# A change to a kernel

A Trainium2 kernel in raw Bass. Each change is traced through the code before it is run; then its result is given, and at the end why.

## The inputs

The reference program's inputs, by name, type and shape:

~~~text
x: float32 [1250, 1024]
src: int32 [20000]
dst: int32 [20000]
L0_gnn_W: float32 [1024, 1024]
L0_gnn_a: float32 [1, 2048]
L0_mix_w_query_left: float32 [1024, 1024]
L0_mix_w_query_right: float32 [1024, 1024]
L0_mix_w_key: float32 [1024, 1024]
L0_mix_w_value: float32 [1024, 1024]
L0_ffn_gate_W: float32 [1024, 8]
L0_ffn_gate_b: float32 [8]
L0_ffn_expert_W: float32 [8, 1024, 1024]
L0_ffn_expert_b: float32 [8, 1024]
~~~

## The kernel

This version passes the check below. Parts that the changes do not touch are left out, as marked.

~~~python
from contextlib import ExitStack
import concourse.bass as bass
from concourse import mybir
def gps_layer(nc, x, src, dst, gnn_W, gnn_a, w_ql, w_qr, w_key, w_value, gate_W, gate_b, expert_W, expert_b, out):
    f32, f32r = mybir.dt.float32, mybir.dt.float32r
    f16, bf16 = mybir.dt.float16, mybir.dt.bfloat16
    i32, i16, u8 = mybir.dt.int32, mybir.dt.int16, mybir.dt.uint8
    ALU, ACT, AX = mybir.AluOpType, mybir.ActivationFunctionType, mybir.AxisListType
    P = 128
    N, D = x.shape
    E = src.shape[0]
    NE = expert_b.shape[0]
    NT = (N + P - 1) // P
    KB = D // P
    HALF = 512
    NH = D // HALF
    MB = HALF // P
    ROWS = [min(P, N - t * P) for t in range(NT)]
    EP = 125
    EC = E // EP
    assert EP * EC == E
    NB = 7
    GSH = 8
    GS = 1 << GSH
    NGR = (N + GS - 1) // GS
    NBK = NGR * NT
    NC = (E + NBK * (P - 1)) // P
    NC = (NC + 15) // 16 * 16
    TB = 2
    NTK = NC // TB
    NEG_SLOPE, GNN_EPS, LN_EPS, GATE_EPS, W_THRES, TOPK = 0.1, 1e-5, 1e-5, 1e-4, 0.1, 2
    NBLK = (TOPK * N + NE * P) // P
    NSLOT = NBLK + 2
    AT_ONCE = 3
    F32_MAX = 3.4028234e38
    QC = []
# ... lines 37 to 39 left out
    QW = max(w for _, w in QC)
    assert sum(w for _, w in QC) == N and N % 2 == 0
    base = (nc.sbuf_base + 31) // 32 * 32
    RING, BIG, ACC, RAW, QT, SMALL = 0, 16384, 36864, 47104, 49152, 52224
    ctx = ExitStack()
    with ctx:
        def at(name, word, shape, dt=f32):
            return nc.alloc_sbuf_tensor_at(name, shape, dt, offset=base + 4 * word)
        small_at = [SMALL]
        def small(name, shape, dt=f32):
            words = 1
            for s in shape[1:]:
                words *= s
            if dt == f16:
                words = (words + 1) // 2
            t = at(name, small_at[0], shape, dt)
            small_at[0] += (words + 7) // 8 * 8
            assert base + 4 * small_at[0] <= nc.sbuf_usable_end
            return t
        def sem(name):
            return ctx.enter_context(nc.semaphore(name))
# ... lines 61 to 67 left out
        UPPER = [sum(KB - i for i in range(m)) * P for m in range(KB)]
        NUP = UPPER[-1] + P
        LOWER = {}
# ... lines 71 to 73 left out
        NLOW = len(LOWER) * P
# ... lines 75 to 84 left out
        A = ACC
# ... lines 86 to 88 left out
        X = A + 6144
        qs = at("qs", X, [P, 3, QW])
        HR = 6
        HOT = X + 1664
# ... lines 93 to 95 left out
        CNT = A + 8960
# ... lines 97 to 106 left out
        TAIL = BIG + 2 * KB * N
# ... lines 108 to 110 left out
        off_i = at("off_i", TAIL + GS // 2 + NC, [P, P], i32)
        assert TAIL + GS // 2 + NC + P <= ACC and NC <= 2 * P
        run8 = at("run8", RING + 14336, [P, NBK, EC], u8)
        R1 = RING + 13312
        pos_i = at("pos_i", R1, [P, EC], i32)
        pos_f = at("pos_f", R1 + 160, [P, EC])
        part_f = at("part_f", R1 + 320, [P, EC])
        hi_i = at("hi_i", R1 + 480, [P, EC], i32)
        in8 = at("in8", QT, [P, NBK, EC], u8)
        HB = NT // 2
        place = at("place", QT + 2000, [P, HB, EC])
        bk_f = at("bk_f", QT + 2800, [P, EC], f16)
        iota_b = at("iota_b", QT + 2880, [P, NBK], f16)
        tab_0 = at("tab_0", QT, [P, NC], i32)
        tri = at("tri", RAW - 1024, [P, P])
        BS = 64
        assert NBK <= BS - NGR
        ends = at("ends", RAW - 896, [P, NGR, NT + 1])
        tot = at("tot", RAW - 832, [P, NBK])
        gb_i = at("gb_i", RAW - 768, [P, NBK], i32)
        gb_f = at("gb_f", RAW - 704, [P, NBK])
        gb_cum = at("gb_cum", RAW - 640, [P, NBK])
        place0 = at("place0", RAW - 576, [P, NBK])
# ... lines 134 to 137 left out
        ATT_N = NT * P
# ... lines 139 to 158 left out
        EX = BIG + 3 * KB * D
# ... lines 160 to 163 left out
        bias = at("bias", EX + 4 * D, [P, 2, D])
        assert EX + 6 * D <= RAW
        res = at("res", SMALL - D, [P, D])
        G = RAW
        def gate(name, shape, dt=f32):
            nonlocal G
            words = 1
            for d in shape[1:]:
                words *= d
            if dt in (f16, bf16):
                words = (words + 1) // 2
            t = at(name, G, shape, dt)
            G += (words + 7) // 8 * 8
            assert G <= SMALL - D
            return t
# ... lines 179 to 202 left out
        tokv = gate("tokv", [P, NT])
        tri2 = gate("tri2", [P, P])
        io16 = gate("io16", [P, P], f16)
        tok_r = gate("tok_r", [P, 2 * NT, P], f16)
        tok_c = gate("tok_c", [P, 2 * NT, NSLOT], f16)
        tok_s = gate("tok_s", [P, 2 * NT, NSLOT], bf16)
        tok_w = gate("tok_w", [P, 2 * NT, 3, NSLOT], bf16)
        w_part = gate("w_part", [P, 3, 2 * NT], bf16)
        w_rest = gate("w_rest", [P, 2 * NT])
        slot_f = gate("slot_f", [P, NSLOT])
        slot_e = gate("slot_e", [P, NSLOT])
        ident = small("ident", [P, P])
        ones = small("ones", [P, P])
# ... lines 216 to 226 left out
        SH = small_at[0]
        small_at[0] += 2 * EC
        addr_i = at("addr_i", SH, [P, EC], i32)
        val_i = at("val_i", SH + EC, [P, EC], i32)
        src_i = at("src_i", SH, [P, EC], i32)
        dst_i = at("dst_i", SH + EC, [P, EC], i32)
# ... lines 233 to 241 left out
        w_slot = small("w_slot", [P, NSLOT])
# ... lines 243 to 247 left out
        ps = ctx.enter_context(nc.psum_tensor("ps", [P, 8, HALF], f32))
        kv_d = nc.dram_tensor("kv_d", (D, D), f32).ap()
        mix_d = nc.dram_tensor("mix_d", (N, D), f32).ap()
        xn2_d = nc.dram_tensor("xn2_d", (N, D), f32).ap()
        h_d = nc.dram_tensor("h_d", (N, D), f32).ap()
        q_d = nc.dram_tensor("q_d", (D, N), f32).ap()
        al_d = nc.dram_tensor("al_d", (NT * P, 1), f32).ap()
        tab_d = nc.dram_tensor("tab_d", (P * NC, 1), i32).ap()
        def half(w, h):
            return w.rearrange("(k p) n -> p k n", p=P)[:, :, h * HALF:(h + 1) * HALF]
        CH = [half(w_value, 0), half(w_key, 0), half(w_key, 1), half(w_value, 1), half(w_key, 0), half(w_key, 1),
              half(gnn_W, 0), half(gnn_W, 1)]
        C_W, C_END = 6, 8
        NQ = 2 * KB
        def q_unit(i):
            return (w_ql, w_qr)[i % 2].rearrange("(k p) n -> p k n", p=P)[:, :, i // 2 * P:(i // 2 + 1) * P]
        UNITS = 4
        owner, first = [], {}
        def phase(name, owners):
            first[name] = len(owner)
            owner.extend(owners)
        G_PIECES = []
# ... lines 270 to 276 left out
        LOW_KEYS = list(LOWER)
        LOW_BANKS = [LOW_KEYS[i:i + 4] for i in range(0, len(LOW_KEYS), 4)]
# ... lines 279 to 297 left out
        def released(n):
            return (s_free_act if owner[n] == "act" else s_free_dve), owner[:n + 1].count(owner[n])
        def q_job(i, c):
            return first["Q"] + 3 * i + c
        def mix_job(t, h):
            return first["MIX"] + NH * t + h
        s_x = [sem(f"s_xt{t}") for t in range(NT)]
        s_raw = [sem(f"s_raw{i}") for i in range(2)]
        s_const, s_edges, s_a, s_gw = (sem(n) for n in ("s_const", "s_edges", "s_a", "s_gw"))
# ... lines 307 to 321 left out
        s_hhi, s_hlo = sem("s_hhi"), sem("s_hlo")
        s_hot, s_counted, s_cadd, s_cz = sem("s_hot"), sem("s_counted"), sem("s_cadd"), sem("s_cz")
        s_tz0, s_tz, s_scat, s_tabr = sem("s_tz0"), sem("s_tz"), sem("s_scat"), sem("s_tabr")
        s_off, s_offp, s_offi = sem("s_off"), sem("s_offp"), sem("s_offi")
        s_tri, s_tot, s_totp, s_pos = sem("s_tri"), sem("s_tot"), sem("s_totp"), sem("s_pos")
        s_z, s_e, s_att, s_atthi, s_attlo = sem("s_z"), sem("s_e"), sem("s_att"), sem("s_atthi"), sem("s_attlo")
        s_mx = [sem(f"s_mx{i}") for i in range(2)]
# ... lines 329 to 340 left out
        s_gx, s_tok, s_tr, s_lhi, s_llo, s_mm, s_ye = (sem(n) for n in (
            "s_gx", "s_tok", "s_tr", "s_lhi", "s_llo", "s_mm", "s_ye"))
        s_passed = sem("s_passed")
        s_row, s_put, s_res, s_sum2, s_sc = sem("s_row"), sem("s_put"), sem("s_res"), sem("s_sum2"), sem("s_sc")
# ... lines 345 to 349 left out
        GNN_END = gnn_job[NT - 1] + 3
        def tick_slots(j):
            per_job = 2
            return range(min(NTK, per_job * max(0, j - 2)), min(NTK, per_job * max(0, j - 1)))
        TICK_JOBS = 2 + (NTK + 1) // 2
        assert TICK_JOBS <= 3 * NQ + 2 * NH * 2
        @block.sync
        def _(sp):
            def load_unit(u):
                c, r = divmod(u, UNITS)
                if u >= 2:
                    sp.wait_ge(s_wlo, u - 1)
                sp.dma_start(w_raw[:, u % 2], CH[c][:, 2 * r:2 * r + 2, :]).then_inc(s_raw[u % 2], 16)
            for t in range(NT):
                sp.dma_start(acc[0:ROWS[t], t, :], x[t * P:t * P + ROWS[t], :]).then_inc(s_x[t], 16)
            sp.dma_start(src_i[0:EP, :], src.rearrange("(p c) -> p c", c=EC)).then_inc(s_edges, 16)
            sp.dma_start(dst_i[0:EP, :], dst.rearrange("(p c) -> p c", c=EC)).then_inc(s_edges, 16)
            sp.wait_ge(s_tz0, 1)
            sp.dma_start(tab_d.rearrange("(p c) o -> p (c o)", c=NC), tab_0[:, :]).then_inc(s_tz, 16)
            u = 0
            while u < 2 * UNITS + 2:
# ... lines 371 to 390 left out
            def load_q(i):
                sp.dma_start(q_in[i % 3][:, :, :], q_unit(i)).then_inc(s_q[i % 3], 16)
# ... lines 393 to 395 left out
            for h in range(NH):
# ... lines 397 to 400 left out
                if h == 0:
                    sp.wait_ge(s_scat, 16 * EC)
                    sp.dma_start(tab_i[:, :], tab_d.rearrange("(p c) o -> p (c o)", c=NC)).then_inc(s_tabr, 16)
            sp.wait_ge(s_alsum, 1)
            sp.dma_start(al_d.rearrange("(t p) o -> p (t o)", p=P), al[:, :], allow_slow_non_contiguous=True).then_inc(s_ald, 16)
            for s in s_kvs:
                sp.wait_ge(s, 16 * 2 * NH)
            def load_tile(t):
                i, w = NQ + t, ROWS[t]
                for c, (lo, n) in enumerate(QC):
                    if lo < t * P + w and t * P < lo + n:
                        sp.wait_ge(s_qs[c], 16 * KB)
                sp.dma_start(q_in[i % 3][:, :, 0:w], q_d.rearrange("(b p) n -> p b n", p=P)[:, :, t * P:t * P + w]).then_inc(s_q[i % 3], 16)
# ... lines 414 to 465 left out
            def load_expert(e, running=None):
                for k in range(KB):
                    if running is not None and k == AT_ONCE:
                        sp.wait_ge(s_gx, first_block[running] * 16 + 32)
                    if e >= 1:
                        sp.wait_ge(s_elo, KB * (e - 1) + k + 1)
                    sp.dma_start(e_raw[k][:, :], expert_W[e, k * P:(k + 1) * P, :]).then_inc(s_er[k], 16)
            def load_bias(e):
                sp.dma_start(bias[:, e % 2, :], expert_b[e:e + 1, :].partition_broadcast(P)).then_inc(s_bias[e % 2], 16)
            sp.wait_ge(s_x2, NT)
            sp.wait_ge(s_full, GNN_END)
# ... lines 477 to 482 left out
            for e in range(NE - 1):
                if e + 2 < NE:
                    load_expert(e + 2, running=e)
                if e >= 1:
                    sp.wait_ge(s_ye, first_block[e] * 2 + 2)
                    load_bias(e + 1)
            sp.wait_ge(s_sc, first_block[NE] * 16 + 16)
            sp.sem_inc(s_passed, 1)
            for i in range(2):
                sp.wait_ge(s_x2s[i], 16 * (NT // 2))
        @block.gpsimd
        def _(pool):
# ... lines 495 to 497 left out
            nc.gpsimd.affine_select(out=ident[:, :], in_=ident[:, :], compare_op=ALU.not_equal, fill=1.0,
                                    base=0, pattern=[[-1, P]], channel_multiplier=1).then_inc(s_const, 1)
            nc.gpsimd.iota(rank[:, :], [[-1, NE]], base=NE, channel_multiplier=0,
                           allow_small_or_imprecise_dtypes=True).then_inc(s_const, 1)
            nc.gpsimd.memset(tab_0[:, :], 0).then_inc(s_tz0, 1)
            nc.gpsimd.memset(hexp[:, :], -0.5).then_inc(s_pool, 1)
            nc.gpsimd.iota(iota_b[:, :], [[1, NBK]], base=0, channel_multiplier=0,
                           allow_small_or_imprecise_dtypes=True).then_inc(s_tri, 1)
            pool.wait_ge(s_full, NB)
            nc.gpsimd.memset(tri[:, :], 0.0).then_inc(s_pool, 1)
            pool.wait_ge(s_pool, 3)
            nc.gpsimd.affine_select(out=tri[:, :], in_=tri[:, :], compare_op=ALU.is_ge, fill=1.0,
                                    base=0, pattern=[[-1, P]], channel_multiplier=1).then_inc(s_tri, 1)
            nc.gpsimd.iota(chunk_no[:, :], [[P, 2]], base=0, channel_multiplier=1,
                           allow_small_or_imprecise_dtypes=True).then_inc(s_tri, 1)
            pool.wait_ge(s_tz, 16)
            pool.wait_ge(s_pos, 1)
            for j in range(EC):
                nc.gpsimd.indirect_dma_start(out=tab_d, out_offset=bass.IndirectOffsetOnAxis(ap=addr_i[0:EP, j:j + 1], axis=0),
                                             in_=val_i[0:EP, j:j + 1], in_offset=None).then_inc(s_scat, 16)
            nc.gpsimd.iota(iota_g[:, :], [[1, GS]], base=1, channel_multiplier=0,
                           allow_small_or_imprecise_dtypes=True).then_inc(s_cz, 1)
            pool.wait_ge(s_wlo, UNITS * C_END)
            pool.wait_ge(s_alsum, 1)
# ... lines 522 to 555 left out
            nc.gpsimd.affine_select(out=tri2[:, :], in_=tri2[:, :], compare_op=ALU.is_ge, fill=1.0,
                                    base=0, pattern=[[-1, P]], channel_multiplier=1).then_inc(s_tri2, 1)
            nc.gpsimd.iota(tok[:, :], [[P, NT]], base=0, channel_multiplier=1,
                           allow_small_or_imprecise_dtypes=True).then_inc(s_tri2, 1)
            nc.gpsimd.iota(io16[:, :], [[1, P]], base=0, channel_multiplier=0,
                           allow_small_or_imprecise_dtypes=True).then_inc(s_tri2, 1)
            pool.wait_ge(s_gate_used, NT)
            for k in range(KB):
# ... lines 564 to 569 left out
            first_block = [pool.value_load(bounds[0:1, e:e + 1], min_val=0, max_val=NBLK) for e in range(NE + 1)]
            def gather(i):
                nc.gpsimd.tensor_copy(tok_now[:, :], tok_of[:, bass.ds(i, 1)]).then_inc(s_tok, 1)
                pool.wait_ge(s_tok, i + 1)
                pool.sem_inc(s_passed, 1)
                nc.gpsimd.indirect_dma_start(out=gx[:, :], out_offset=None, in_=xn2_d,
                                             in_offset=bass.IndirectOffsetOnAxis(ap=tok_now[:, :], axis=0)).then_inc(s_gx, 16)
            gather(0)
            pool.wait_ge(s_tr, 2)
            gather(1)
            pool.wait_ge(s_wslot, 1)
            pool.dma_start(res[:, :], out[0:P, :]).then_inc(s_sc, 16)
            for e in range(NE):
                pool.wait_ge(s_sc, first_block[e] * 16 + 16)
                pool.sem_inc(s_passed, 1)
                with pool.Fori(first_block[e], first_block[e + 1]) as i:
                    nc.gpsimd.tensor_copy(row_now[:, :], row_of[:, bass.ds(i, 1)]).then_inc(s_row, 1)
                    pool.wait_ge(s_row, i + 1)
                    pool.sem_inc(s_passed, 1)
                    nc.gpsimd.indirect_dma_start(out=res[:, :], out_offset=None, in_=out,
                                                 in_offset=bass.IndirectOffsetOnAxis(ap=row_now[:, :], axis=0),
                                                 bounds_check=N - 1, oob_is_err=False).then_inc(s_res, 16)
                    pool.wait_ge(s_tr, i * 2 + 4)
                    gather(i + 2)
                    pool.wait_ge(s_ye, i * 2 + 3)
                    pool.sem_inc(s_passed, 1)
                    nc.gpsimd.tensor_copy(row_put[:, :], row_of[:, bass.ds(i, 1)]).then_inc(s_put, 1)
                    pool.wait_ge(s_put, i + 1)
                    pool.sem_inc(s_passed, 1)
                    pool.wait_ge(s_sum2, i + 1)
                    pool.sem_inc(s_passed, 1)
                    nc.gpsimd.indirect_dma_start(out=out, out_offset=bass.IndirectOffsetOnAxis(ap=row_put[:, :], axis=0),
                                                 in_=y[:, :], in_offset=None,
                                                 bounds_check=N - 1, oob_is_err=False).then_inc(s_sc, 16)
            pool.wait_ge(s_gx, first_block[NE] * 16 + 32)
            pool.sem_inc(s_passed, 1)
        @block.scalar
        def _(act):
            def split_hi(u):
                c, r = divmod(u, UNITS)
                act.wait_ge(s_raw[u % 2], 16 * (u // 2 + 1))
                if c >= 2 and r == 0 and c in ring_free:
                    act.wait_ge(s_full, ring_free[c])
                nc.scalar.copy(w_hi[c % 2][:, 2 * r:2 * r + 2, :], w_raw[:, u % 2]).then_inc(s_whi, 1)
            def evac(n, dst_ap, rows=P, cols=HALF):
                act.wait_ge(s_full, n + 1)
                i = nc.scalar.copy(dst_ap, ps[0:rows, n % NB, 0:cols])
                if owner[n] == "act":
                    i.then_inc(s_free_act, 1)
                else:
                    i.then_inc(s_hi, 1)
# ... lines 621 to 660 left out
            def q_hi_split(i):
                act.wait_ge(s_q[i % 3], 16 * (i // 3 + 1))
                w = P if i < NQ else ROWS[i - NQ]
                nc.scalar.copy(q_hi[i % 3][:, :, 0:w], q_in[i % 3][:, :, 0:w]).then_inc(s_qhi, 1)
# ... lines 665 to 694 left out
            def h_split(t):
                act.wait_ge(s_x[t], 48)
                nc.scalar.copy(h_hi[0:ROWS[t], t, :], h_in[0:ROWS[t], t, :]).then_inc(s_hhi, 1)
# ... lines 698 to 747 left out
            def expert_hi(e):
                for k in range(KB):
                    act.wait_ge(s_er[k], 16 * (e + 1))
                    nc.scalar.copy(e_hi[e % 2][:, k, :], e_raw[k][:, :]).then_inc(s_ehi, 1)
            def block_hi(i, g):
                act.wait_ge(s_tr, i * 2 + (g + 1))
                nc.scalar.copy(lt_hi[:, MB * g:MB * g + MB, :],
                               ps[:, 4 + g, :].rearrange("p (b c) -> p b c", c=P)).then_inc(s_lhi, 1)
# ... lines 756 to 766 left out
            for e in range(NE):
                if e + 1 < NE:
                    if e >= 1:
                        act.wait_ge(s_mm, first_block[e] * 3)
                    expert_hi(e + 1)
                with act.Fori(first_block[e], first_block[e + 1]) as i:
# ... lines 773 to 777 left out
        def _(dve):
            chained = [0]
            def link(i):
                chained[0] += 1
                i.then_inc(s_chain, 1)
                dve.wait_ge(s_chain, chained[0])
            def split_lo(u):
                c, r = divmod(u, UNITS)
                dve.wait_ge(s_whi, u + 1)
                nc.vector.tensor_tensor(w_lo[c % 2][:, 2 * r:2 * r + 2, :], w_raw[:, u % 2],
                                        w_hi[c % 2][:, 2 * r:2 * r + 2, :].bitcast(f32), ALU.subtract).then_inc(s_wlo, 1)
            hi_count = [0]
            def evac_lo(n, dst_ap, src_ap, hi_ap):
                hi_count[0] += 1
                dve.wait_ge(s_hi, hi_count[0])
                nc.vector.tensor_tensor(dst_ap, src_ap, hi_ap.bitcast(f32), ALU.subtract).then_inc(s_free_dve, 1)
            def norm_stats(t):
                w, v = ROWS[t], mvx[0:ROWS[t], t % 2, :]
                dve.wait_ge(s_x[t], 16)
                for g in range(2):
                    i = nc.vector.bn_stats(stats[0:w, g, :], acc[0:w, t, g * HALF:(g + 1) * HALF])
                link(i)
                link(nc.vector.bn_aggr(v, stats[0:w, :, :].rearrange("p a b -> p (a b)")))
                nc.vector.tensor_copy(mean[0:w, t:t + 1], v[:, 0:1])
                nc.vector.tensor_scalar(v[:, 1:2], v[:, 1:2], LN_EPS, None, ALU.add).then_inc(s_var, 1)
                dve.wait_ge(s_var, t + 1)
            def normalise(t):
                w = ROWS[t]
                dve.wait_ge(s_sd, t + 1)
                link(nc.vector.reciprocal(nt2[0:w, :], sdx[0:w, t % 2:t % 2 + 1]))
                link(nc.vector.scalar_tensor_tensor(nt1[0:w, :], nt2[0:w, :], nt2[0:w, :], mvx[0:w, t % 2, 1:2], ALU.mult, ALU.mult))
                link(nc.vector.tensor_scalar(nt1[0:w, :], nt1[0:w, :], -0.5, 1.5, ALU.mult, ALU.add))
                link(nc.vector.tensor_tensor(rstd[0:w, t:t + 1], nt1[0:w, :], nt2[0:w, :], ALU.mult))
                nc.vector.tensor_scalar(acc[0:w, t, :], acc[0:w, t, :], mean[0:w, t:t + 1], rstd[0:w, t:t + 1],
                                        ALU.subtract, ALU.mult).then_inc(s_xn, 1)
            norm_stats(0)
            for t in range(NT + 1):
                if t + 1 < NT:
                    norm_stats(t + 1)
                if t < NT:
                    normalise(t)
                if t >= 1:
                    w = ROWS[t - 1]
                    dve.wait_ge(s_xhi, t)
                    nc.vector.tensor_tensor(xn_lo[0:w, t - 1, :], acc[0:w, t - 1, :], xn_hi[0:w, t - 1, :].bitcast(f32),
                                            ALU.subtract).then_inc(s_xlo, 1)
            u = 0
            V = nc.vector
            def gram_lo(i):
                m, lo, w = G_PIECES[i]
                off, n = UPPER[m] + lo - m * P, first["G"] + i
                evac_lo(n, gu_lo[:, off:off + w], ps[:, n % NB, 0:w], gu_hi[:, off:off + w])
            for i in range(NB):
                gram_lo(i)
            for _ in range(UNITS):
                split_lo(u)
                u += 1
            dve.wait_ge(s_edges, 32)
            dve.wait_ge(s_tri, 1)
            dve.wait_ge(s_tz, 16)
            e_ = slice(0, EP)
            V.tensor_scalar(pos_i[e_, :], dst_i[e_, :], 7, None, ALU.logical_shift_right)
            link(V.tensor_scalar(hi_i[e_, :], src_i[e_, :], GSH, None, ALU.logical_shift_right))
            V.tensor_scalar(src_i[e_, :], src_i[e_, :], GS - 1, None, ALU.bitwise_and)
            link(V.tensor_scalar(dst_i[e_, :], dst_i[e_, :], P - 1, None, ALU.bitwise_and))
            link(V.scalar_tensor_tensor(bk_f[e_, :], hi_i[e_, :], float(NT), pos_i[e_, :], ALU.mult, ALU.add))
            link(V.scalar_tensor_tensor(val_i[e_, :], src_i[e_, :], float(P), dst_i[e_, :], ALU.mult, ALU.add))
            V.tensor_scalar(val_i[e_, :], val_i[e_, :], 1.0, None, ALU.add)
            def scan_group(g):
                b = slice(g * NT, (g + 1) * NT)
                link(V.tensor_tensor(in8[e_, b, :], bk_f[e_, :].unsqueeze(1).to_broadcast([EP, NT, EC]),
                                     iota_b[e_, b].unsqueeze(2).to_broadcast([EP, NT, EC]), ALU.is_equal))
                flat = in8[e_, b, :].rearrange("p a b -> p (a b)")
                V.tensor_tensor_scan(run8[e_, b, :].rearrange("p a b -> p (a b)"), flat, flat, 0.0, ALU.add, ALU.max)
            left = list(range(NB, len(G_PIECES)))
            for g in range(NGR):
                scan_group(g)
                if left:
# ... lines 856 to 860 left out
                dve.wait_ge(s_full, n + 1)
                nc.vector.tensor_copy(gl_lo[:, LOWER[keys[0]]:LOWER[keys[0]] + w], ps[:, n % NB, 0:w]).then_inc(s_free_dve, 1)
            link(V.memset(ends[:, :, :], 0.0))
            dve.wait_ge(s_tri, 3)
            link(V.tensor_copy(ends[e_, :, 1:NT + 1], run8[e_, :, EC - 1].rearrange("p (g t) -> p g t", t=NT)))
            V.tensor_tensor(tot[e_, :].rearrange("p (g t) -> p g t", t=NT), ends[e_, :, 1:NT + 1], ends[e_, :, 0:NT],
                            ALU.subtract).then_inc(s_tot, 1)
            def bucket_places():
# ... lines 869 to 878 left out
                link(V.tensor_tensor(below[:, :, :], chunk_no[:, :].unsqueeze(2).to_broadcast([P, 2, NBK]),
                                     gb_cum[:, :].unsqueeze(1).to_broadcast([P, 2, NBK]), ALU.is_ge))
                link(V.tensor_reduce(off_f[:, :], below[:, :, :], AX.X, ALU.add))
                V.tensor_scalar(off_f[:, :], off_f[:, :], float(NBK - 1), float(GS), ALU.min, ALU.mult).then_inc(s_off, 1)
            def edge_places(v):
                b = slice(v * HB, (v + 1) * HB)
                link(V.tensor_tensor(place[e_, :, :], run8[e_, b, :], place0[e_, b].unsqueeze(2).to_broadcast([EP, HB, EC]), ALU.add))
                link(V.tensor_tensor(place[e_, :, :], place[e_, :, :], in8[e_, b, :], ALU.mult))
                o = pos_f if v == 0 else part_f
                link(V.tensor_reduce(o[e_, :], place[e_, :, :].rearrange("p a b -> p b a"), AX.X, ALU.add))
                if v >= 1:
                    link(V.tensor_tensor(pos_f[e_, :], pos_f[e_, :], part_f[e_, :], ALU.add))
            def edge_addresses():
                link(V.tensor_copy(pos_i[e_, :], pos_f[e_, :]))
                V.tensor_scalar(addr_i[e_, :], pos_i[e_, :], P - 1, None, ALU.bitwise_and)
                link(V.tensor_scalar(pos_i[e_, :], pos_i[e_, :], P.bit_length() - 1, None, ALU.logical_shift_right))
                V.scalar_tensor_tensor(addr_i[e_, :], addr_i[e_, :], float(NC), pos_i[e_, :], ALU.mult, ALU.add).then_inc(s_pos, 1)
                dve.wait_ge(s_pos, 1)
            for h in range(NH):
# ... lines 898 to 934 left out
            dve.wait_ge(s_offp, 1)
            V.tensor_copy(off_i[0:2, :], ps[0:2, 7, 0:P]).then_inc(s_offi, 1)
            def q_lo_split(i):
                dve.wait_ge(s_qhi, i + 1)
                w = P if i < NQ else ROWS[i - NQ]
                V.tensor_tensor(q_lo[i % 3][:, :, 0:w], q_in[i % 3][:, :, 0:w], q_hi[i % 3][:, :, 0:w].bitcast(f32),
                                ALU.subtract).then_inc(s_qlo, 1)
# ... lines 942 to 970 left out
            REGS = 8
            offset = {}
            def hot(b, j):
                q = TB * b + j
                s = q % HR
                if j == 0 and b >= HR // TB:
                    dve.wait_ge(s_counted, b - HR // TB + 1)
                if q == 0:
                    dve.wait_ge(s_cz, 1)
                    for x in s_hst:
                        dve.wait_ge(x, 16 * (NH * NT // 4))
                V.tensor_scalar(hot_s[:, s, :], iota_g[:, :], s_tab[:, q:q + 1], None, ALU.is_equal)
                V.tensor_scalar(hot_d[:, s, :], iota_g[:, 0:P], d_tab[:, q:q + 1], None, ALU.is_equal).then_inc(s_hot, 1)
            def add(b, j):
                q = TB * b + j
# ... lines 986 to 988 left out
                if q % REGS == 0:
                    r, c = divmod(q, P)
                    _, offset["now"] = nc.values_load_multi_w_load_instructions(
                        off_i[r:r + 1, c:c + REGS], engines=(mybir.EngineType.DVE,), min_val=0, max_val=(NBK - 1) * GS)
                if j == 0:
                    dve.wait_ge(s_counted, b + 1)
                if q >= 1:
                    dve.wait_ge(s_cadd, q)
                flat = cnt[:, :, :, :].rearrange("p g t s -> p (g t s)")
                o = flat[:, bass.ds(offset["now"][q % REGS], GS)]
                V.tensor_tensor(o, ps[:, 7, j * GS:(j + 1) * GS], o, ALU.add).then_inc(s_cadd, 1)
            def ticks_start(j):
                before, after = tick_slots(j - 1), tick_slots(j + 1)
                for x in range(TB):
                    if len(before) > 1:
                        add(before[1], x)
                    if len(after) > 0:
                        hot(after[0], x)
            def ticks_middle(j):
                now, after = tick_slots(j), tick_slots(j + 1)
                for x in range(TB):
                    if len(after) > 1:
                        hot(after[1], x)
                    if len(now) > 0:
                        add(now[0], x)
            def q_product(j):
                i, c = divmod(j, 3)
                if i % 2 == 1:
                    n, w = q_job(i, c), QC[c][1]
                    dve.wait_ge(s_full, n + 1)
                    dve.wait_ge(s_free_act, released(q_job(i - 1, c))[1])
                    V.tensor_tensor(qs[:, c, 0:w], ps[:, n % NB, 0:w], qs[:, c, 0:w], ALU.mult).then_inc(s_free_dve, 1)
# ... lines 1021 to 1036 left out
            def scores(t):
                z = att[t % 2][:, :, :]
                dve.wait_ge(s_alb[t % 2], 16 * (t // 2 + 1))
                if t == 1:
                    dve.wait_ge(s_full, first["GNN"])
                if t >= 2:
                    dve.wait_ge(s_atthi, t - 1)
                    dve.wait_ge(s_attlo, t - 1)
                    dve.wait_ge(s_sum, t - 1)
                link(nc.vector.tensor_tensor(z, al_bc[:, t % 2, :].unsqueeze(1).to_broadcast([P, NT, P]),
                                             ar[:, :].unsqueeze(2).to_broadcast([P, NT, P]), ALU.add))
                nc.vector.scalar_tensor_tensor(z, z, NEG_SLOPE, z, ALU.mult, ALU.max).then_inc(s_z, 1)
            def weights(t):
                w, z = ROWS[t], att[t % 2][:, :, :]
                dve.wait_ge(s_e, t + 1)
                if t == 0:
                    dve.wait_ge(s_cadd, NC)
                g, c = divmod(t * P, GS)
                nc.vector.scalar_tensor_tensor(z[:, :, 0:w], z[:, :, 0:w], F32_MAX, cnt[:, g, :, c:c + w],
                                               ALU.min, ALU.mult).then_inc(s_att, 1)
            def att_split(t):
                dve.wait_ge(s_atthi, t + 1)
                nc.vector.tensor_tensor(att_lo[t % 2][:, :, :], att[t % 2][:, :, :], att_hi[t % 2][:, :, :].bitcast(f32),
                                        ALU.subtract).then_inc(s_attlo, 1)
            def h_split(t):
                dve.wait_ge(s_hhi, t + 1)
                nc.vector.tensor_tensor(h_lo[0:ROWS[t], t, :], h_in[0:ROWS[t], t, :], h_hi[0:ROWS[t], t, :].bitcast(f32),
                                        ALU.subtract).then_inc(s_hlo, 1)
# ... lines 1065 to 1126 left out
            def over_experts(v):
                return v.unsqueeze(2).to_broadcast([P, NT, NE])
            def over_tiles(v):
                return v.unsqueeze(1).to_broadcast([P, NT, NE])
# ... lines 1131 to 1135 left out
            S = sc[:, :, :]
# ... lines 1137 to 1140 left out
            def choose(pick, scores):
                link(V.tensor_tensor(g_key[:, :, :], scores, over_experts(g_m[:, :]), ALU.is_ge))
                link(V.tensor_tensor(g_key[:, :, :], g_key[:, :, :], over_tiles(rank[:, :]), ALU.mult))
                link(V.tensor_reduce(g_t[:, :], g_key[:, :, :], AX.X, ALU.max))
                link(V.tensor_tensor(pick, g_key[:, :, :], over_experts(g_t[:, :]), ALU.is_equal))
# ... lines 1146 to 1192 left out
            link(V.tensor_scalar(slot_f[:, :], ps[:, 7, 0:NSLOT], -1.0, None, ALU.add))
            V.tensor_scalar(tok_of[:, :], slot_f[:, :], 0.0, None, ALU.max).then_inc(s_route, 1)
            dve.sem_inc(s_ye, 2)
            def expert_lo(e):
                for k in range(KB):
                    dve.wait_ge(s_ehi, KB * e + k + 1)
                    V.tensor_tensor(e_lo[e % 2][:, k, :], e_raw[k][:, :], e_hi[e % 2][:, k, :].bitcast(f32),
                                    ALU.subtract).then_inc(s_elo, 1)
            def block_lo(i, g):
                dve.wait_ge(s_lhi, i * 2 + (g + 1))
                V.tensor_tensor(lt_lo[:, MB * g:MB * g + MB, :], ps[:, 4 + g, :].rearrange("p (b c) -> p b c", c=P),
                                lt_hi[:, MB * g:MB * g + MB, :].bitcast(f32), ALU.subtract).then_inc(s_llo, 1)
# ... lines 1205 to 1231 left out
            dve.wait_ge(s_wsum, 1)
            V.tensor_reduce(w_slot[:, :], ps[:, 7, 0:3 * NSLOT].rearrange("p (j s) -> p s j", j=3), AX.X, ALU.add).then_inc(s_wslot, 1)
            first_block = [dve.value_load(bounds[0:1, e:e + 1], min_val=0, max_val=NBLK) for e in range(NE + 1)]
            for e in range(NE):
                if e + 1 < NE:
                    expert_lo(e + 1)
                dve.wait_ge(s_bias[e % 2], 16 * (e // 2 + 1))
                with dve.Fori(first_block[e], first_block[e + 1]) as i:
                    block_lo(i + 1, 0)
                    dve.wait_ge(s_sc, i * 16 + 16)
                    for h in range(NH):
                        c = slice(h * HALF, (h + 1) * HALF)
                        dve.wait_ge(s_mm, i * 3 + (2 + h))
                        V.tensor_tensor(y[:, c], ps[:, h, :], bias[:, e % 2, c], ALU.add).then_inc(s_ye, 1)
                    block_lo(i + 1, 1)
                    dve.wait_ge(s_res, i * 16 + 16)
                    dve.wait_ge(s_ye, i * 2 + 4)
                    V.scalar_tensor_tensor(y[:, :], y[:, :], w_slot[:, bass.ds(i, 1)], res[:, :],
                                           ALU.mult, ALU.add).then_inc(s_sum2, 1)
        @block.tensor
        def _(pe):
            def bank_free(n):
                if n >= NB:
                    pe.wait_ge(*released(n - NB))
            def chunk_ready(c):
                pe.wait_ge(s_wlo, UNITS * (c + 1))
            def three(o, lh, ll, rh, rl, k, last_k):
                nc.tensor.matmul(o, lh, rh, start=(k == 0), stop=False)
                nc.tensor.matmul(o, lh, rl, start=False, stop=False)
                return nc.tensor.matmul(o, ll, rh, start=False, stop=(k == last_k))
            def gram_piece(i, t):
                m, lo, w = G_PIECES[i]
                r = ROWS[t]
                a, b = (v[0:r, t, m * P:(m + 1) * P] for v in (xn_hi, xn_lo))
                c, d = (v[0:r, t, lo:lo + w] for v in (xn_hi, xn_lo))
                last = three(ps[:, i % NB, 0:w], a, b, c, d, t, NT - 1)
                if t == NT - 1:
                    last.then_inc(s_full, 1)
# ... lines 1270 to 1287 left out
            def bucket_totals():
                pe.wait_ge(s_tot, 1)
                nc.tensor.matmul(ps[:, 7, 0:NBK], tri[0:EP, :], tot[0:EP, :], start=True, stop=True)
                nc.tensor.matmul(ps[:, 7, NBK:2 * NBK], ones[0:EP, :], tot[0:EP, :], start=True, stop=True).then_inc(s_totp, 1)
            def bucket_offsets():
                pe.wait_ge(s_off, 1)
                nc.tensor.transpose(ps[0:2, 7, 0:P], off_f[:, :], ident[:, :]).then_inc(s_offp, 1)
            def gram(k, m, part):
                if k <= m:
                    off = UPPER[k] + (m - k) * P
                    return (gu_hi, gu_lo)[part][:, off:off + P]
                off = LOWER[(k, m)]
                return (gl_hi, gl_lo)[part][:, off:off + P]
# ... lines 1301 to 1329 left out
            def transposes(n, tile, g, w):
                for b in range(MB):
                    last = nc.tensor.transpose(ps[:, n % NB, b * P:b * P + w], tile[0:w, (MB * g + b) * P:(MB * g + b + 1) * P],
                                               ident[0:w, 0:w])
                last.then_inc(s_full, 1)
# ... lines 1335 to 1340 left out
            def nodes_times_chunk(c, name, start_job):
                for t in range(NT):
                    n, w = start_job + t, ROWS[t]
                    bank_free(n)
                    for k in range(KB):
                        if t == 0 and k % 2 == 0:
                            pe.wait_ge(s_wlo, UNITS * c + k // 2 + 1)
                        last = three(ps[0:w, n % NB, :], xt_hi[:, k, t * P:t * P + w], xt_lo[:, k, t * P:t * P + w],
                                     w_hi[c % 2][:, k, :], w_lo[c % 2][:, k, :], k, KB - 1)
                    last.then_inc(s_full, 1)
# ... lines 1351 to 1353 left out
            def tick(b):
                pe.wait_ge(s_hot, TB * (b + 1))
                if b == 0:
                    pe.wait_ge(s_offi, 1)
                else:
                    pe.wait_ge(s_cadd, TB * b)
                for j in range(TB):
                    s = (TB * b + j) % HR
                    last = nc.tensor.matmul(ps[:, 7, j * GS:(j + 1) * GS], hot_d[:, s, :], hot_s[:, s, :], start=True, stop=True)
                last.then_inc(s_counted, 1)
# ... lines 1364 to 1393 left out
            for t in range(NT + 3):
                if t < NT:
# ... lines 1396 to 1409 left out
                    pe.wait_ge(s_sum, t + 1)
                    nc.tensor.matmul(ps[0:w, n % NB, 0:2], att_sum[:, t % 2, 0:w], ones[:, 0:2], start=True, stop=True).then_inc(s_full, 1)
                if t >= 3:
                    i = t - 3
                    w = ROWS[i]
                    if i == 0:
                        pe.wait_ge(s_gw, 32)
                        pe.wait_ge(s_cadd, NC)
                    pe.wait_ge(*released(tr_job[i] + 1))
                    for k in range(KB):
# ... lines 1420 to 1430 left out
            nc.tensor.matmul(ps[:, 7, 0:NE], tri2[:, :], g_tot[:, :], start=True, stop=True)
            nc.tensor.matmul(ps[:, 7, NE:2 * NE], ones[:, :], g_tot[:, :], start=True, stop=True).then_inc(s_gtotp, 1)
            for c in range(2):
                pe.wait_ge(s_toks, c + 1)
# ... lines 1435 to 1438 left out
            def block_transposes(g):
                for b in range(MB):
                    k = MB * g + b
                    last = nc.tensor.transpose(ps[:, 4 + g, b * P:(b + 1) * P], gx[:, k * P:(k + 1) * P], ident[:, :])
                last.then_inc(s_tr, 1)
            pe.wait_ge(s_route, 1)
            first_block = [pe.value_load(bounds[0:1, e:e + 1], min_val=0, max_val=NBLK) for e in range(NE + 1)]
# ... lines 1446 to 1453 left out
            for e in range(NE):
                pe.wait_ge(s_elo, KB * (e + 1))
                with pe.Fori(first_block[e], first_block[e + 1]) as i:
                    for g in range(2):
                        pe.wait_ge(s_llo, i * 2 + (g + 1))
                        for h in range(NH):
                            c = slice(h * HALF, (h + 1) * HALF)
                            if g == 0:
                                pe.wait_ge(s_ye, i * 2 + (1 + h))
                            for k in range(MB * g, MB * g + MB):
                                last = three(ps[:, h, :], lt_hi[:, k, :], lt_lo[:, k, :], e_hi[e % 2][:, k, c], e_lo[e % 2][:, k, c],
# ... lines 1465 to 1472 left out
_INS = ["x", "src", "dst", "L0_gnn_W", "L0_gnn_a", "L0_mix_w_query_left", "L0_mix_w_query_right", "L0_mix_w_key",
        "L0_mix_w_value", "L0_ffn_gate_W", "L0_ffn_gate_b", "L0_ffn_expert_W", "L0_ffn_expert_b"]
def kernel(**inputs):
# ... lines 1476 to 1480 left out
    for name in _INS:
        a = np.ascontiguousarray(inputs[name])
        arrays["in_" + name] = a
        args.append(nc.dram_tensor("in_" + name, a.shape, mybir.dt.from_np(a.dtype), kind="ExternalInput").ap())
    y = nc.dram_tensor("out_0", inputs["x"].shape, mybir.dt.float32, kind="ExternalOutput").ap()
# ... lines 1486 to 1489 left out
~~~

## The check

Each version is built for the chip and then run in the instruction-level simulator with its race detector on. The run must end, and the outputs must be finite and agree with the reference within bounds. A version can fail by a data race, a semaphore race, a deadlock, NaN or inf, wrong values, a read of memory that it has not written, or a refusal by the build. The simulator fills memory that was never written with NaN and refuses most reads of bytes that still belong to an earlier tile. The race detector takes semaphore waits and drains, with what follows from them, as order. Queue order serves between TensorE's matmuls and transposes, except in the row-tile case below; on another engine it does not order a compute instruction's write after an earlier compute instruction's read, whatever the distance. It also counts as data races, when nothing orders them, two engines on one PSUM bank and 32-partition quadrant, reads included; two matmuls from different row tiles of one tiling mode into one bank and quadrant; and two Pool instructions in which different Q7 cores both read or both write the same 16 partitions, the cores being counted from each operand's start partition. A wait on an engine's compute instruction covers its earlier compute instructions. Most reads of SBUF or PSUM bytes last written under another tensor's name are refused, padding included.

## Change 1, to the kernel above

~~~diff
--- before.py
+++ after.py
@@ -114,14 +114,13 @@
         R1 = RING + 13312
         pos_i = at("pos_i", R1, [P, EC], i32)
         pos_f = at("pos_f", R1 + 160, [P, EC])
-        part_f = at("part_f", R1 + 320, [P, EC])
         hi_i = at("hi_i", R1 + 480, [P, EC], i32)
         in8 = at("in8", QT, [P, NBK, EC], u8)
         HB = NT // 2
         place = at("place", QT + 2000, [P, HB, EC])
         bk_f = at("bk_f", QT + 2800, [P, EC], f16)
-        iota_b = at("iota_b", QT + 2880, [P, NBK], f16)
-        tab_0 = at("tab_0", QT, [P, NC], i32)
+        tab_0 = at("tab_0", QT + 2000, [P, NC], i32)
+        place_sum = at("place_sum", BIG + 17408, [P, HB, EC])
         tri = at("tri", RAW - 1024, [P, P])
         BS = 64
         assert NBK <= BS - NGR
@@ -203,12 +202,14 @@
         tokv = gate("tokv", [P, NT])
         tri2 = gate("tri2", [P, P])
         io16 = gate("io16", [P, P], f16)
+        YB = G
         tok_r = gate("tok_r", [P, 2 * NT, P], f16)
         tok_c = gate("tok_c", [P, 2 * NT, NSLOT], f16)
         tok_s = gate("tok_s", [P, 2 * NT, NSLOT], bf16)
         tok_w = gate("tok_w", [P, 2 * NT, 3, NSLOT], bf16)
         w_part = gate("w_part", [P, 3, 2 * NT], bf16)
         w_rest = gate("w_rest", [P, 2 * NT])
+        yb = at("yb", YB, [P, D])
         slot_f = gate("slot_f", [P, NSLOT])
         slot_e = gate("slot_e", [P, NSLOT])
         ident = small("ident", [P, P])
@@ -322,6 +323,7 @@
         s_hhi, s_hlo = sem("s_hhi"), sem("s_hlo")
         s_hot, s_counted, s_cadd, s_cz = sem("s_hot"), sem("s_counted"), sem("s_cadd"), sem("s_cz")
         s_tz0, s_tz, s_scat, s_tabr = sem("s_tz0"), sem("s_tz"), sem("s_scat"), sem("s_tabr")
+        s_edge, s_in = sem("s_edge"), sem("s_in")
         s_off, s_offp, s_offi = sem("s_off"), sem("s_offp"), sem("s_offi")
         s_tri, s_tot, s_totp, s_pos = sem("s_tri"), sem("s_tot"), sem("s_totp"), sem("s_pos")
         s_z, s_e, s_att, s_atthi, s_attlo = sem("s_z"), sem("s_e"), sem("s_att"), sem("s_atthi"), sem("s_attlo")
@@ -362,8 +364,9 @@
                 sp.dma_start(w_raw[:, u % 2], CH[c][:, 2 * r:2 * r + 2, :]).then_inc(s_raw[u % 2], 16)
             for t in range(NT):
                 sp.dma_start(acc[0:ROWS[t], t, :], x[t * P:t * P + ROWS[t], :]).then_inc(s_x[t], 16)
-            sp.dma_start(src_i[0:EP, :], src.rearrange("(p c) -> p c", c=EC)).then_inc(s_edges, 16)
-            sp.dma_start(dst_i[0:EP, :], dst.rearrange("(p c) -> p c", c=EC)).then_inc(s_edges, 16)
+                if t == 0:
+                    sp.dma_start(src_i[0:EP, :], src.rearrange("(p c) -> p c", c=EC)).then_inc(s_edges, 16)
+                    sp.dma_start(dst_i[0:EP, :], dst.rearrange("(p c) -> p c", c=EC)).then_inc(s_edges, 16)
             sp.wait_ge(s_tz0, 1)
             sp.dma_start(tab_d.rearrange("(p c) o -> p (c o)", c=NC), tab_0[:, :]).then_inc(s_tz, 16)
             u = 0
@@ -501,8 +504,12 @@
                            allow_small_or_imprecise_dtypes=True).then_inc(s_const, 1)
             nc.gpsimd.memset(tab_0[:, :], 0).then_inc(s_tz0, 1)
             nc.gpsimd.memset(hexp[:, :], -0.5).then_inc(s_pool, 1)
-            nc.gpsimd.iota(iota_b[:, :], [[1, NBK]], base=0, channel_multiplier=0,
-                           allow_small_or_imprecise_dtypes=True).then_inc(s_tri, 1)
+            e_ = slice(0, EP)
+            pool.wait_ge(s_edge, 1)
+            for g in range(NGR):
+                for b in range(g * NT, (g + 1) * NT):
+                    last = nc.gpsimd.tensor_scalar(in8[e_, b, :], bk_f[e_, :], float(b), None, ALU.is_equal)
+                last.then_inc(s_in, 1)
             pool.wait_ge(s_full, NB)
             nc.gpsimd.memset(tri[:, :], 0.0).then_inc(s_pool, 1)
             pool.wait_ge(s_pool, 3)
@@ -580,23 +587,23 @@
             pool.wait_ge(s_wslot, 1)
             pool.dma_start(res[:, :], out[0:P, :]).then_inc(s_sc, 16)
             for e in range(NE):
-                pool.wait_ge(s_sc, first_block[e] * 16 + 16)
-                pool.sem_inc(s_passed, 1)
                 with pool.Fori(first_block[e], first_block[e + 1]) as i:
+                    pool.wait_ge(s_tr, i * 2 + 4)
+                    gather(i + 2)
+                    pool.wait_ge(s_sc, first_block[e] * 16 + 16)
+                    pool.sem_inc(s_passed, 1)
                     nc.gpsimd.tensor_copy(row_now[:, :], row_of[:, bass.ds(i, 1)]).then_inc(s_row, 1)
                     pool.wait_ge(s_row, i + 1)
                     pool.sem_inc(s_passed, 1)
                     nc.gpsimd.indirect_dma_start(out=res[:, :], out_offset=None, in_=out,
                                                  in_offset=bass.IndirectOffsetOnAxis(ap=row_now[:, :], axis=0),
                                                  bounds_check=N - 1, oob_is_err=False).then_inc(s_res, 16)
-                    pool.wait_ge(s_tr, i * 2 + 4)
-                    gather(i + 2)
                     pool.wait_ge(s_ye, i * 2 + 3)
                     pool.sem_inc(s_passed, 1)
                     nc.gpsimd.tensor_copy(row_put[:, :], row_of[:, bass.ds(i, 1)]).then_inc(s_put, 1)
                     pool.wait_ge(s_put, i + 1)
                     pool.sem_inc(s_passed, 1)
-                    pool.wait_ge(s_sum2, i + 1)
+                    pool.wait_ge(s_sum2, i + 2)
                     pool.sem_inc(s_passed, 1)
                     nc.gpsimd.indirect_dma_start(out=out, out_offset=bass.IndirectOffsetOnAxis(ap=row_put[:, :], axis=0),
                                                  in_=y[:, :], in_offset=None,
@@ -816,6 +823,12 @@
                     norm_stats(t + 1)
                 if t < NT:
                     normalise(t)
+                if t == 2:
+                    dve.wait_ge(s_edges, 32)
+                    nc.vector.tensor_scalar(pos_i[0:EP, :], dst_i[0:EP, :], 7, None, ALU.logical_shift_right)
+                    link(nc.vector.tensor_scalar(hi_i[0:EP, :], src_i[0:EP, :], GSH, None, ALU.logical_shift_right))
+                    nc.vector.scalar_tensor_tensor(bk_f[0:EP, :], hi_i[0:EP, :], float(NT), pos_i[0:EP, :],
+                                                   ALU.mult, ALU.add).then_inc(s_edge, 1)
                 if t >= 1:
                     w = ROWS[t - 1]
                     dve.wait_ge(s_xhi, t)
@@ -832,21 +845,10 @@
             for _ in range(UNITS):
                 split_lo(u)
                 u += 1
-            dve.wait_ge(s_edges, 32)
-            dve.wait_ge(s_tri, 1)
-            dve.wait_ge(s_tz, 16)
             e_ = slice(0, EP)
-            V.tensor_scalar(pos_i[e_, :], dst_i[e_, :], 7, None, ALU.logical_shift_right)
-            link(V.tensor_scalar(hi_i[e_, :], src_i[e_, :], GSH, None, ALU.logical_shift_right))
-            V.tensor_scalar(src_i[e_, :], src_i[e_, :], GS - 1, None, ALU.bitwise_and)
-            link(V.tensor_scalar(dst_i[e_, :], dst_i[e_, :], P - 1, None, ALU.bitwise_and))
-            link(V.scalar_tensor_tensor(bk_f[e_, :], hi_i[e_, :], float(NT), pos_i[e_, :], ALU.mult, ALU.add))
-            link(V.scalar_tensor_tensor(val_i[e_, :], src_i[e_, :], float(P), dst_i[e_, :], ALU.mult, ALU.add))
-            V.tensor_scalar(val_i[e_, :], val_i[e_, :], 1.0, None, ALU.add)
             def scan_group(g):
                 b = slice(g * NT, (g + 1) * NT)
-                link(V.tensor_tensor(in8[e_, b, :], bk_f[e_, :].unsqueeze(1).to_broadcast([EP, NT, EC]),
-                                     iota_b[e_, b].unsqueeze(2).to_broadcast([EP, NT, EC]), ALU.is_equal))
+                dve.wait_ge(s_in, g + 1)
                 flat = in8[e_, b, :].rearrange("p a b -> p (a b)")
                 V.tensor_tensor_scan(run8[e_, b, :].rearrange("p a b -> p (a b)"), flat, flat, 0.0, ALU.add, ALU.max)
             left = list(range(NB, len(G_PIECES)))
@@ -861,7 +863,7 @@
                 dve.wait_ge(s_full, n + 1)
                 nc.vector.tensor_copy(gl_lo[:, LOWER[keys[0]]:LOWER[keys[0]] + w], ps[:, n % NB, 0:w]).then_inc(s_free_dve, 1)
             link(V.memset(ends[:, :, :], 0.0))
-            dve.wait_ge(s_tri, 3)
+            dve.wait_ge(s_tri, 2)
             link(V.tensor_copy(ends[e_, :, 1:NT + 1], run8[e_, :, EC - 1].rearrange("p (g t) -> p g t", t=NT)))
             V.tensor_tensor(tot[e_, :].rearrange("p (g t) -> p g t", t=NT), ends[e_, :, 1:NT + 1], ends[e_, :, 0:NT],
                             ALU.subtract).then_inc(s_tot, 1)
@@ -882,13 +884,19 @@
                 V.tensor_scalar(off_f[:, :], off_f[:, :], float(NBK - 1), float(GS), ALU.min, ALU.mult).then_inc(s_off, 1)
             def edge_places(v):
                 b = slice(v * HB, (v + 1) * HB)
-                link(V.tensor_tensor(place[e_, :, :], run8[e_, b, :], place0[e_, b].unsqueeze(2).to_broadcast([EP, HB, EC]), ALU.add))
-                link(V.tensor_tensor(place[e_, :, :], place[e_, :, :], in8[e_, b, :], ALU.mult))
-                o = pos_f if v == 0 else part_f
-                link(V.tensor_reduce(o[e_, :], place[e_, :, :].rearrange("p a b -> p b a"), AX.X, ALU.add))
+                o = place_sum if v == 0 else place
+                if v == 1:
+                    dve.wait_ge(s_tz, 16)
+                link(V.tensor_tensor(o[e_, :, :], run8[e_, b, :], place0[e_, b].unsqueeze(2).to_broadcast([EP, HB, EC]), ALU.add))
+                link(V.tensor_tensor(o[e_, :, :], o[e_, :, :], in8[e_, b, :], ALU.mult))
                 if v >= 1:
-                    link(V.tensor_tensor(pos_f[e_, :], pos_f[e_, :], part_f[e_, :], ALU.add))
+                    link(V.tensor_tensor(place_sum[e_, :, :], place_sum[e_, :, :], place[e_, :, :], ALU.add))
             def edge_addresses():
+                V.tensor_scalar(src_i[e_, :], src_i[e_, :], GS - 1, None, ALU.bitwise_and)
+                link(V.tensor_scalar(dst_i[e_, :], dst_i[e_, :], P - 1, None, ALU.bitwise_and))
+                link(V.scalar_tensor_tensor(val_i[e_, :], src_i[e_, :], float(P), dst_i[e_, :], ALU.mult, ALU.add))
+                V.tensor_scalar(val_i[e_, :], val_i[e_, :], 1.0, None, ALU.add)
+                link(V.tensor_reduce(pos_f[e_, :], place_sum[e_, :, :].rearrange("p a b -> p b a"), AX.X, ALU.add))
                 link(V.tensor_copy(pos_i[e_, :], pos_f[e_, :]))
                 V.tensor_scalar(addr_i[e_, :], pos_i[e_, :], P - 1, None, ALU.bitwise_and)
                 link(V.tensor_scalar(pos_i[e_, :], pos_i[e_, :], P.bit_length() - 1, None, ALU.logical_shift_right))
@@ -989,7 +997,8 @@
                 if q % REGS == 0:
                     r, c = divmod(q, P)
                     _, offset["now"] = nc.values_load_multi_w_load_instructions(
-                        off_i[r:r + 1, c:c + REGS], engines=(mybir.EngineType.DVE,), min_val=0, max_val=(NBK - 1) * GS)
+                        off_i[r:r + 1, c:c + REGS], engines=(mybir.EngineType.DVE,), min_val=0, max_val=(NBK - 1) * GS,
+                        skip_runtime_bounds_check_because="the table is made by min with NBK - 1 times GS")
                 if j == 0:
                     dve.wait_ge(s_counted, b + 1)
                 if q >= 1:
@@ -1193,6 +1202,7 @@
             link(V.tensor_scalar(slot_f[:, :], ps[:, 7, 0:NSLOT], -1.0, None, ALU.add))
             V.tensor_scalar(tok_of[:, :], slot_f[:, :], 0.0, None, ALU.max).then_inc(s_route, 1)
             dve.sem_inc(s_ye, 2)
+            dve.sem_inc(s_sum2, 1)
             def expert_lo(e):
                 for k in range(KB):
                     dve.wait_ge(s_ehi, KB * e + k + 1)
@@ -1238,15 +1248,16 @@
                 dve.wait_ge(s_bias[e % 2], 16 * (e // 2 + 1))
                 with dve.Fori(first_block[e], first_block[e + 1]) as i:
                     block_lo(i + 1, 0)
-                    dve.wait_ge(s_sc, i * 16 + 16)
+                    dve.wait_ge(s_sum2, i + 1)
                     for h in range(NH):
                         c = slice(h * HALF, (h + 1) * HALF)
                         dve.wait_ge(s_mm, i * 3 + (2 + h))
-                        V.tensor_tensor(y[:, c], ps[:, h, :], bias[:, e % 2, c], ALU.add).then_inc(s_ye, 1)
+                        V.tensor_tensor(yb[:, c], ps[:, h, :], bias[:, e % 2, c], ALU.add).then_inc(s_ye, 1)
                     block_lo(i + 1, 1)
+                    dve.wait_ge(s_sc, i * 16 + 16)
                     dve.wait_ge(s_res, i * 16 + 16)
                     dve.wait_ge(s_ye, i * 2 + 4)
-                    V.scalar_tensor_tensor(y[:, :], y[:, :], w_slot[:, bass.ds(i, 1)], res[:, :],
+                    V.scalar_tensor_tensor(y[:, :], yb[:, :], w_slot[:, bass.ds(i, 1)], res[:, :],
                                            ALU.mult, ALU.add).then_inc(s_sum2, 1)
         @block.tensor
         def _(pe):
~~~

### Trace

1. The diff in order.
 - SBUF map: `part_f` and `iota_b` go, `tab_0` moves from QT to QT + 2000, and `place_sum` appears at BIG + 17408.
 - Gate area: `yb` [P, D] is laid over `tok_r` and what follows.
 - Semaphores: `s_edge` and `s_in` are new.
 - SP: the edge loads move to after tile 0 of x.
 - Pool start: the `iota_b` iota goes, and `in8` is made by NBK `tensor_scalar` instructions.
 - Pool expert loop: `gather(i + 2)` moves to the front, the `s_sc` wait moves inside the loop, and the `s_sum2` wait becomes i + 2.
 - DVE: `bk_f` is made at t == 2. The old edge block splits between there and `edge_addresses`. `scan_group` waits on `s_in`, `s_tri` 3 becomes 2, and `edge_places` uses `place_sum`.
 - DVE `add`: a bounds check is skipped at the register load.
 - DVE expert loop: `s_sum2` gets a starting increment, bias sums go to `yb`, and the wait on `s_sc` moves behind them.

2. `bk_f` and `in8`. DVE at t == 2 waits `s_edges` 32, which is both loads complete. It writes `pos_i` and then `hi_i` with a link, and a wait on the later DVE instruction covers the earlier one. `bk_f` then increments `s_edge`. Pool waits `s_edge` 1 and writes `in8[e_, b, :]` for b from 0 to NBK - 1. Each operand is SBUF with start partition 0, so each Q7 core keeps its own 16 partitions. The last instruction of group g raises `s_in` to g + 1, and `dve.wait_ge(s_in, g + 1)` covers the earlier writes of that group. The u8 output holds 0 or 1. Closed.

3. Does `tab_0` collide at its new place? It takes QT + 2000 up to at most 2256 words, since NC <= 2 * P. `bk_f` begins at QT + 2800, clear of it. `place` begins on the same word, but v = 0 writes `place_sum`, and v = 1 first runs `dve.wait_ge(s_tz, 16)`, which is the full completion of the table DMA. `in8` must end below QT + 2000, as it already had to before `place`. Closed.

4. `s_tri` count. The removed iota gave one increment, leaving `tri` and `chunk_no`, which make 2. DVE waits for 2 before `s_tot`, and PE reaches `tri` through `s_tot`. The `s_tri` wait 1 disappears with its block. Closed.

5. Address arithmetic. `val_i` lies on `dst_i`, and `addr_i` on `src_i`. In `edge_addresses` both masked values are linked before `val_i` is computed in place. The +1 follows a link, and the linked reduction covers it before `addr_i` overwrites `src_i`. `place_sum` is written under its own name at v = 0, added to at every v >= 1, and then reduced. The sum over buckets equals the old `pos_f + part_f`. At `BIG + 17408` its neighbours are only partly printed, `TAIL` being 16384 + 16 N with KB = 8, so that placement cannot be settled fully. `bucket_places` is partly left out too.

6. `yb`. It takes D = 1024 words, and `tok_r` takes NT * P words. The bytes under it belong to routing data whose PE reads end before `s_wsum`, which DVE waits for before its expert loop. Both halves of `yb` are written before `dve.wait_ge(s_ye, i * 2 + 4)` and the read. The next write to `yb` follows `dve.wait_ge(s_sum2, i + 1)`. With the starting increment, at i = 0 this needs 1; at i = 1 it needs 2, which is sum 0. Closed.

7. `y` and `res`. The write of `y` in block i follows `dve.wait_ge(s_sc, i * 16 + 16)`: the initial DMA plus scatters 0 to i - 1. Pool's scatter i waits `s_sum2` i + 2, meaning sum i. So two scatters never share `s_sc` in flight, because sum i itself waited for scatter i - 1. The `res` gather for i + 1 comes after sum i. Closed.

8. Can the front `gather(i + 2)` deadlock? At i = 0 it needs `s_tr` 4, the transposes of blocks 0 and 1. Block 1 was gathered before the loop. Its transposes need banks 4 and 5 freed by `block_lo(0, g)`, not by anything of Pool's block 0. For a middle i, `block_lo(i, 1)` sits in DVE iteration i - 1 ahead of the `s_sc` wait. `s_tr` also shows that the previous `gx` data landed, so `tok_now` is free. No cycle in the printed lines.

9. `row_now`. It is rewritten in block i after the previous iteration waited for sum i - 1, and that sum waited `s_res` i * 16. The previous gather with these indices has ended. Closed.

10. `row_put`. Which line ends scatter i - 1's use of the index buffer before block i rewrites it? The write is `nc.gpsimd.tensor_copy(row_put[:, :], ...)` after `pool.wait_ge(s_ye, i * 2 + 3)`. Before the change, the increment taking `s_ye` to 2i + 3 came after DVE's `wait_ge(s_sc, i * 16 + 16)`, so Pool learned that scatter i - 1 was complete. After the change, that increment comes from the first `yb` half, which waits only on `s_sum2` i + 1, `s_mm`, and `s_lhi` through `block_lo`.

11. By hand, for an expert with first_block = 0 and two blocks. Block 0: Pool copies `row_put`, waits `s_sum2` 2 and issues scatter 0, which takes `s_sc` from 16 to 32 on completion. Block 1: Pool waits `s_tr` 6, then `s_sc` first_block * 16 + 16 = 16, already met without scatter 0. It issues the `res` gather and waits `s_ye` 5. DVE in block 1 gets there with `s_sum2` 2, having last waited `s_sc` 16. Pool rewrites `row_put` while `s_sc` may still be 16, with scatter 0 holding `row_put` as its offset operand.

12. Does another wait cover it? `s_sum2` i + 2 of block 1 comes after the copy. `s_tr` 6 comes from PE, which depends on `s_gx` and the `lo` splits, none waiting for scatter 0. The `s_row` and `s_tok` waits cover earlier Pool instructions, but not completion of a DMA. The Trainium skill's DMA page gives the completion semaphore as the ordering a kernel author has. If the index read counted as finished with descriptor generation on Pool, the `s_row` wait could cover it. Against that, the passing code gives the scatter its own second copy of the same indices and rewrites it only after a wait implying completion. The first block of each expert is safe, since its `s_sc` wait is exact; later blocks are not. With about 2N / NE assignments per expert, a second block is likely.

13. Weighing. The early edge work, the table move and `yb` close on printed lines, and `place_sum` has partly unseen neighbours. The one broken order is the write of `row_put` against scatter i - 1, left open when DVE's `s_sc` wait moved behind the `s_ye` increments. It is structural on every second block of an expert. The forecast is a data race on `row_put`, with the doubt of how long the index read is counted.

Verdict before the run: it fails with a data race (chance of passing: 36 in 100).

### Result

The version failed with a data race.

~~~text
RaceCondition: Single-core race (core 0)
WRITE(row_put_211) without proper synchronization with prior op READ(row_put_211) that updates s_sc to 64, but this WRITE only waited on s_sc >= 48.
Prior Instruction I-1910 :  PL DMACopy out=[dt.float32@out_0_set:[[1024, 1250], [1, 1024]]] in=[dt.float32@y_143_set:[[1024, 128], [1, 1024]], dt.int32@row_put_211_set:[[1, 128], [1, 1]], R[Pool_val_1249_1908]] queue=qPoolDynamic mode=Copy oob_is_err=False cce_op=AluOpType.bypass single_packet=False ant_dge_precooked=False  update:S[s_sc]+=16
Current Instruction I-1903 :  PL TensorCopy out=[dt.int32@row_put_211_set:[[1, 128], [1, 1]]] in=[dt.int32@row_of_207_set:R[Pool_tmp_1890][[29, 128], [1, 1]]]  update:S[s_put]++1
~~~

## Trying a fix

Steps 10 to 12 found it. The 48 is Pool's front wait with `first_block[e]` 2; scatter 2 (I-1910) raises `s_sc` to 64, while block 3's copy (I-1903) rewrites `row_put`. That copy needs `s_sc` i * 16 + 16; waiting there keeps `yb` and the early gathers.

~~~diff
--- before.py
+++ after.py
@@ -600,4 +600,6 @@
                                                  bounds_check=N - 1, oob_is_err=False).then_inc(s_res, 16)
                     pool.wait_ge(s_ye, i * 2 + 3)
+                    pool.sem_inc(s_passed, 1)
+                    pool.wait_ge(s_sc, i * 16 + 16)
                     pool.sem_inc(s_passed, 1)
                     nc.gpsimd.tensor_copy(row_put[:, :], row_of[:, bass.ds(i, 1)]).then_inc(s_put, 1)
~~~

In block 3 the new wait asks for 64, which is scatter 2 complete, before `row_put` is rewritten. Scatter i - 1 is already issued by then and waits for nothing of block i, so no cycle arises; scatter i comes later on Pool, so its increment is ordered after the wait. One more register expression and a second fault, likeliest around `place_sum` or `yb` beside left-out lines, remain as risks. Chance of passing: 85 in 100.

The patched version passed the check.

The run confirms that the added wait closes the race; on a chip the patched version was not run. It cures the fault: the offset buffer is rewritten only after scatter i - 1 completes. Given up is the overlap of that copy with scatter i - 1. One reading names only one source: "The 48 is Pool's front wait with `first_block[e]` 2", while DVE's block 2 wait, reached through `s_sum2`, gives 48 too.

## Why change 1 failed

The deciding rule comes from the message: the checker counts the offset read of an indirect DMA until the DMA's completion increment. Before the change, DVE's `dve.wait_ge(s_sc, i * 16 + 16)` stood in front of the additions that raise `s_ye`, so Pool's `s_ye` wait protected `row_put`. Whether the Q7 cores have finished with the offsets earlier is open, so harm on a chip is unclear; no run on a chip is shown.

The trace in hindsight. Steps 10 and 11 decided it, and they hold: `s_ye` no longer implied the earlier scatter's completion. The result settles step 12's doubt for the checker, and leaves the chip open. Step 6 (end of the routing reads under `yb`), step 8 (PE's transposes) and step 5 (neighbours of `place_sum`) rested partly on left-out lines. The patched version keeps all three arrangements and passes the check. Step 1 was wrong in one detail: with the 1250 rows of `out` in the message NT is 10, so `tok_r` takes 1280 words and the 1024 words of `yb` lie wholly inside it, not over what follows.

To carry over. When a semaphore wait is moved behind an increment, list the other engines' waits on that increment and check which buffers relied on it, the offset operand of an indirect DMA included. Work out which completion value those waits still imply after the move; here it was the one of a block earlier.
